# A change to a kernel

A Trainium2 kernel in raw Bass. Each change is traced through the code before it is run; then its result is given, and at the end why.

## The inputs

From the reference program:

~~~python
kernel_name = 'mk_decoder_postln_d4_seqx_r8_5c126a'
~~~

The reference program's inputs, by name, type and shape:

~~~text
x: float32 [8, 128, 128]
ctx_768: float32 [8, 77, 96]
mask_BxS_bf1: bool [8, 128]
mask_BxS2_bf1: bool [8, 77]
L0_attn_Wq: float32 [128, 128]
L0_attn_Wk: float32 [128, 128]
L0_attn_Wv: float32 [128, 128]
L0_xattn_Wq: float32 [128, 1024]
L0_xattn_Wk: float32 [96, 1024]
L0_xattn_Wv: float32 [96, 1024]
L0_xattn_Wo: float32 [1024, 128]
L0_xattn_bo: float32 [128]
L0_ffn_W1: float32 [128, 512]
L0_ffn_b1: float32 [512]
L0_ffn_A1: float32 [3, 128, 8]
L0_ffn_B1: float32 [3, 8, 512]
L0_ffn_R1: float32 [128, 3]
L0_ffn_W2: float32 [512, 128]
L0_ffn_b2: float32 [128]
L0_ffn_A2: float32 [3, 512, 8]
L0_ffn_B2: float32 [3, 8, 128]
L0_ffn_R2: float32 [512, 3]
L1_attn_qkv_w: float32 [384, 128]
L1_attn_qkv_b: float32 [384]
L1_attn_proj_w: float32 [128, 128]
L1_attn_proj_b: float32 [128]
L1_xattn_Wq: float32 [128, 1024]
L1_xattn_Wk: float32 [96, 1024]
L1_xattn_Wv: float32 [96, 1024]
L1_xattn_Wo: float32 [1024, 128]
L1_xattn_bo: float32 [128]
L1_ffn_clip_x: float32 [1]
L1_ffn_clip_down: float32 [1]
L1_ffn_w_gate: float32 [352, 128]
L1_ffn_w_up: float32 [352, 128]
L1_ffn_w_down: float32 [128, 352]
L2_attn_Wq: float32 [128, 128]
L2_attn_Wk: float32 [128, 128]
L2_attn_Wv: float32 [256, 128]
L2_attn_Wg: float32 [256, 128]
L2_attn_Wo: float32 [128, 256]
L2_attn_g_norm_w: float32 [64]
L2_xattn_Wq: float32 [128, 128]
L2_xattn_Wk: float32 [96, 128]
L2_xattn_Wv: float32 [96, 128]
L2_xattn_W_film_in: float32 [128, 256]
L2_xattn_b_film_in: float32 [256]
L2_xattn_W_film_out: float32 [128, 256]
L2_xattn_b_film_out: float32 [256]
L2_xattn_g_norm_in: float32 [128]
L2_xattn_b_norm_in: float32 [128]
L2_xattn_g_norm_out: float32 [128]
L2_xattn_b_norm_out: float32 [128]
L2_xattn_g_ffn: float32 [128]
L2_xattn_b_ffn: float32 [128]
L2_xattn_W1: float32 [128, 512]
L2_xattn_b1: float32 [512]
L2_xattn_W2: float32 [512, 128]
L2_xattn_b2: float32 [128]
L2_xattn_log_dt: float32 [128]
L2_xattn_A_re: float32 [128, 64]
L2_xattn_A_im: float32 [128, 64]
L2_xattn_C_re: float32 [128, 64]
L2_xattn_C_im: float32 [128, 64]
L2_xattn_D_skip: float32 [128]
L2_xattn_mod_gate: float32 []
L2_ffn_Wg: float32 [16, 128]
L2_ffn_We_gate: float32 [16, 64, 128]
L2_ffn_We_up: float32 [16, 64, 128]
L2_ffn_We_down: float32 [16, 128, 64]
L2_ffn_Ws_gate: float32 [256, 128]
L2_ffn_Ws_up: float32 [256, 128]
L2_ffn_Ws_down: float32 [128, 256]
L2_ffn_Wsg: float32 [1, 128]
L3_attn_wq: float32 [128, 128]
L3_attn_wk: float32 [128, 128]
L3_attn_wv: float32 [128, 128]
L3_attn_wo: float32 [128, 128]
L3_xattn_Wq: float32 [128, 512]
L3_xattn_Wk: float32 [96, 512]
L3_xattn_Wv: float32 [96, 512]
L3_xattn_Wo: float32 [512, 128]
L3_xattn_bo: float32 [128]
L3_ffn_W_r: float32 [128, 128]
L3_ffn_W_k: float32 [128, 128]
L3_ffn_W_v: float32 [128, 128]
L3_ffn_mu_r: float32 [128]
L3_ffn_mu_k: float32 [128]
~~~

## The kernel

This version passes the check below. Parts that the changes do not touch are left out, as marked.

~~~python
from contextlib import ExitStack
import concourse.bass as bass
from concourse import mybir
F32 = mybir.dt.float32
ALU = mybir.AluOpType
ACT = mybir.ActivationFunctionType
AX = mybir.AxisListType.X
B, S, D = 8, 128, 128
SK, DC = 77, 96
SLOTS = range(4)
HALVES = B // len(SLOTS)
GH = 8
# ... lines 13 to 33 left out
LATE = {
# ... lines 35 to 38 left out
    "l2x_maskf": (128, 616), "l2x_tmaskf": (128, 8),
    "l2f_wr": (128, 17), "l2f_gate": (128, 1280), "l2f_up": (128, 1280), "l2f_down": (128, 1280),
    "l2f_sel": (17, 1280),
    "l3a_w": (128, 512), "l3a_wv": (128, 128), "l3a_wo": (128, 128), "l3a_cos": (128, 128),
# ... lines 43 to 49 stand in the diff
COL = {n: i for i, n in enumerate([
    "l0x_bo", "l1x_bo", "l3x_bo", "l1a_bp", "clip_x", "clip_down", "g_in", "b_in", "g_ffn", "b_ffn",
    "g_out", "b_out", "b2", "gate", "mu_r", "mu_k", "log_dt", "d_skip"])}
LOAD_ORDER = [
    ["cols", "l0a_w", "ident", "center", "mean", "ones_row"],
    ["l0x_wq", "l0x_wk", "l0x_wv", "l0x_wo"],
    ["l0f_ar1", "l0f_w1", "l0f_b1", "l0f_ar2", "l0f_w2", "l0f_b2"],
# ... lines 57 to 63 stand in the diff
    ["l3x_wq", "l3x_wk", "l3x_wv", "l3x_wo"],
    ["l3f_w"],
]
LOAD_NAMES = ["l0a", "l0x", "l0f", "l1a", "l1x", "l1f", "l2a", "l2x", "l2f", "l3a", "l3x", "l3f"]
LOAD_LAST = ["l2f", "l3a", "l3x", "l3f"]
def st_norm(p):
    return f"pe:{p}cent act:{p}sq pe:{p}var act:{p}lnv act:{p}rstd dve:{p}x".split()
# ... lines 71 to 103 left out
def st_film():
    top = [f"dve:l2x.{n}{r}" for r in range(TOP_K // 8) for n in ("top", "cut")]
    return ["pe:l2x.qk", "pe:l2x.v", "act:l2x.qc", "dve:l2x.kc", "pe:l2x.scores", "dve:l2x.vc", "dve:l2x.scaled",
            "pool:l2x.work", *top, *"""dve:l2x.nmax act:l2x.exp dve:l2x.picked dve:l2x.sum
            dve:l2x.rsum dve:l2x.rmean dve:l2x.probs dve:l2x.mean pe:l2x.meanT act:l2x.meanTc pe:l2x.ct act:l2x.ctc
# ... lines 109 to 115 stand in the diff
    steps = """pe:l2f.route dve:l2f.nmax act:l2f.exp act:l2f.expw dve:l2f.w1 dve:l2f.w dve:l2f.top dve:l2f.two
        dve:l2f.cut dve:l2f.sel dve:l2f.sum dve:l2f.rsum dve:l2f.gates pe:l2f.gT act:l2f.gTc""".split()
    for g in range(5):
        steps += [f"pe:l2f.gu{g}", f"act:l2f.silu{g}", f"dve:l2f.u{g}", f"dve:l2f.hw{g}"]
# ... lines 120 to 129 left out
class Events:
# ... lines 131 to 139 left out
        self.last = {}
    def rank(self, name):
        return self.ranks[name]
    def value(self, eng, n, s):
        return (n + s // 4 * self.total[eng]) * (16 if eng == "sp" else 1)
    def after(self, name, s):
        eng, n = self.where[name]
        return self.sems[eng][s % 4], self.value(eng, n, s)
    def done(self, name, s):
        eng, n = self.where[name]
        assert self.last.get((eng, s), 0) == n - 1, f"{name} is out of order"
        self.last[eng, s] = n
        return self.sems[eng][s % 4], 16 if eng == "sp" else 1
# ... lines 153 to 168 left out
class Memory:
    def __init__(self, nc, ctx):
        def sb(name, shape):
            return ctx.enter_context(nc.sbuf_tensor(name, shape, F32))
# ... lines 173 to 180 left out
        self.toeplitz = self.early[:, :].rearrange("p (d t) -> p d t", d=D)
        self.x_all = sb("x_all", [128, B, S])
        self.ctx_all = sb("ctx_all", [DC, B, SK])
        self.carried = sb("carried", [128, B, 384])
        self.work = sb("work", [128, 4, 3176])
        self.y = HALVES * [sb(f"y{s}", [128, S]) for s in SLOTS]
        self.sq = HALVES * [sb(f"sq{s}", [128, S]) for s in SLOTS]
        self.rstd = HALVES * [sb(f"rstd{s}", [128, S]) for s in SLOTS]
        self.x = [self.x_all[:, b, :] for b in range(B)]
        self.ctx = [self.ctx_all[:, b, :] for b in range(B)]
# ... lines 191 to 203 stand in the diff
        mm, tr = nc.tensor.matmul, nc.tensor.transpose
        V = nc.vector
        G = nc.gpsimd
        ident = W["ident"]
        loaded = {n: ctx.enter_context(nc.semaphore(f"loaded_{n}")) for n in ["inputs", *LOAD_NAMES]}
        count = {n: 16 * len(g) for n, g in zip(LOAD_NAMES, LOAD_ORDER)}
        count["inputs"] = 16 * 2
# ... lines 211 to 217 stand in the diff
        nums = [q.num for v in sems.values() for q in v]
        cleared = range(min(nums), max(nums) + 1)
        assert len(cleared) == len(nums)
        def A(s):
            return M.ps[s][:, 0, :]
        def Bk(s):
            return M.ps[s][:, 1, :]
        def wk(s, a, n, rows=128):
            return M.work[0:rows, s % 4, a:a + n]
        def sm(s, a, n, rows=128):
            return M.small[s][0:rows, a:a + n]
        def bc(ap, shape):
            return ap.broadcast_to(shape)
# ... lines 231 to 240 left out
        def norm_pe(pe, E, s, p, y):
            yield E.rank(p + "cent")
            pe.wait_ge(*E.after(y, s))
            mm(A(s)[:, 0:128], W["center"], M.y[s][:, :], start=True, stop=True).then_inc(*E.done(p + "cent", s))
            yield E.rank(p + "var")
            pe.wait_ge(*E.after(p + "sq", s))
            mm(A(s)[:, 128:256], W["mean"], M.sq[s][:, :], start=True, stop=True).then_inc(*E.done(p + "var", s))
# ... lines 248 to 261 left out
        def l0a_pe(pe, E, s):
# ... lines 263 to 276 left out
            tr(Bk(s)[:, 128:256], wk(s, 384, 128), ident).then_inc(*E.done("l0a.probsT", s))
# ... lines 278 to 281 left out
        def l0a_act(act, E, s):
            yield E.rank("l0a.qkv")
            act.wait_ge(*E.after("l0a.proj", s))
            act_fn(wk(s, 0, 384), A(s)[:, 0:384], ACT.Copy).then_inc(*E.done("l0a.qkv", s))
# ... lines 286 to 291 left out
            act_fn(wk(s, 512, 128), Bk(s)[:, 128:256], ACT.Copy).then_inc(*E.done("l0a.probsTc", s))
        def l0a_dve(dve, E, s):
            yield E.rank("l0a.max")
            dve.wait_ge(*E.after("l0a.logits", s))
            V.tensor_reduce(sm(s, 0, 1), Bk(s)[:, 0:128], AX, ALU.max, negate=True).then_inc(*E.done("l0a.max", s))
# ... lines 297 to 306 left out
        def cross_pe(pe, E, s, p, heads, x):
# ... lines 308 to 356 left out
            pe.wait_ge(*E.after(f"{p}.{heads // GH - 1}.out", s))
# ... lines 358 to 362 left out
        def cross_act(act, E, s, p, heads):
            for g in range(heads // GH):
# ... lines 365 to 367 left out
                act_fn(wk(s, 0, 512), A(s), ACT.Copy).then_inc(*E.done(q + "qc", s))
                yield E.rank(q + "vc")
                act.wait_ge(*E.after(q + "v", s))
                act_fn(wk(s, 1024, 512, SK), A(s)[0:SK, :], ACT.Copy).then_inc(*E.done(q + "vc", s))
# ... lines 372 to 377 left out
                act_fn(wk(s, 0, 512, SK), A(s)[0:SK, :], ACT.Copy).then_inc(*E.done(q + "probsTa", s))
                yield E.rank(q + "out")
                act.wait_ge(*E.after(q + "av", s))
                act_fn(wk(s, 2152 + g * 512, 512), A(s), ACT.Copy).then_inc(*E.done(q + "out", s))
        def cross_dve(dve, E, s, p, heads):
            for g in range(heads // GH):
# ... lines 384 to 391 left out
                V.tensor_reduce(r3(sm(s, 0, GH), 2), scores, AX, ALU.max).then_inc(*E.done(q + "max", s))
# ... lines 393 to 399 left out
                V.tensor_reduce(sm(s, 8, GH), r3(probs, GH), AX, ALU.add).then_inc(*E.done(q + "sum", s))
# ... lines 401 to 418 left out
        def mole_pe(pe, E, s, x):
            if s == 0:
                pe.wait_ge(loaded["l0f"], count["l0f"])
            for k, chunks, at in (("1", 1, 0), ("2", 4, 128)):
# ... lines 423 to 426 left out
                for c in range(chunks):
                    src = M.x[s][:, :] if k == "1" else wk(s, 160 + c * 128, 128)
# ... lines 429 to 432 left out
                tr(Bk(s)[0:25, 256:384], wk(s, 0, 25), ident).then_inc(*E.done(q + "zT", s))
# ... lines 434 to 447 left out
        def mole_act(act, E, s):
            for k in "12":
# ... lines 450 to 457 left out
                act_fn(wk(s, 32, 128, 25), Bk(s)[0:25, 256:384], ACT.Copy).then_inc(*E.done(q + "zTc", s))
# ... lines 459 to 462 left out
        def mole_dve(dve, E, s, x):
            for k in "12":
# ... lines 465 to 469 left out
                V.tensor_reduce(sm(s, 0, 1), gz[:, 24:27], AX, ALU.max, negate=True).then_inc(*E.done(q + "max", s))
# ... lines 471 to 516 left out
        def flow_act(act, E, s):
# ... lines 518 to 532 left out
            act_fn(wk(s, 1152, 256), A(s)[:, 0:256], ACT.Copy).then_inc(*E.done("l1a.kvTc", s))
        def flow_dve(dve, E, s, x):
# ... lines 535 to 542 left out
            V.tensor_reduce(sm(s, 0, 2), r3(wk(s, 0, 256), 2), AX, ALU.add).then_inc(*E.done("l1a.sums", s))
# ... lines 544 to 559 left out
            V.tensor_reduce(sm(s, 4, 2), r3(wk(s, 640, 256), 2), AX, ALU.add).then_inc(*E.done("l1a.sums2", s))
# ... lines 561 to 577 left out
            V.tensor_reduce(sm(s, 8, 1), wk(s, 896, 128), AX, ALU.max, negate=True).then_inc(*E.done("l1a.srcmax", s))
# ... lines 579 to 586 left out
            V.tensor_scalar(sm(s, 10, 1), sm(s, 9, 1), 1.0 / S, None, ALU.mult).then_inc(*E.done("l1a.srcn", s))
# ... lines 588 to 617 left out
        def ffn_up_dve(dve, E, s):
# ... lines 619 to 631 left out
            V.tensor_tensor(M.carried[:, s, :], wk(s, 128, 384), Bk(s)[:, 0:384], ALU.mult).then_inc(*E.done("l1f.h", s))
# ... lines 633 to 658 left out
        def ret_pe(pe, E, s, x):
# ... lines 660 to 668 left out
            mm(Bk(s), M.x[s][:, :], W["l2a_vg"], start=True, stop=True).then_inc(*E.done("l2a.vg", s))
# ... lines 670 to 682 left out
            tr(A(s)[:, 128:256], wk(s, 2432, 128), ident).then_inc(*E.done("l2a.ogT", s))
# ... lines 684 to 688 left out
        def ret_act(act, E, s):
            yield E.rank("l2a.vgc")
            act.wait_ge(*E.after("l2a.vg", s))
            act_fn(wk(s, 768, 512), Bk(s), ACT.Copy).then_inc(*E.done("l2a.vgc", s))
# ... lines 693 to 706 left out
            act_fn(wk(s, 2560, 256), A(s)[:, 0:256], ACT.Copy).then_inc(*E.done("l2a.ogTc", s))
# ... lines 708 to 722 left out
        def ret_dve(dve, E, s, x):
# ... lines 724 to 728 left out
            V.tensor_tensor(wk(s, 1280, 512), A(s), W["l2a_decay"], ALU.mult).then_inc(*E.done("l2a.decayed", s))
            yield E.rank("l2a.ms")
            dve.wait_ge(*E.after("l2a.sq", s))
            V.tensor_reduce(sm(s, 0, 4), r3(wk(s, 1792, 256), 4), AX, ALU.add).then_inc(*E.done("l2a.ms", s))
# ... lines 733 to 744 left out
        def ret_pool(pool, E, s):
# ... lines 746 to 755 left out
            G.tensor_tensor(wk(s, 2048, 256), wk(s, 2048, 256), W["l2a_gn"], ALU.mult).then_inc(*E.done("l2a.gw", s))
        def film_pe(pe, E, s, x):
# ... lines 758 to 762 left out
            mm(A(s)[:, 128:128 + SK], W["l2x_wk"], M.ctx[s][:, :], start=True, stop=True).then_inc(*E.done("l2x.qk", s))
            yield E.rank("l2x.v")
            mm(Bk(s)[0:SK, 0:128], M.ctx[s][:, :], W["l2x_wv"], start=True, stop=True).then_inc(*E.done("l2x.v", s))
# ... lines 766 to 771 left out
            pe.wait_ge(*E.after("l2x.mean", s))
            tr(Bk(s)[0:SK, 128:256], wk(s, 1308, SK), ident).then_inc(*E.done("l2x.meanT", s))
# ... lines 774 to 785 left out
            yield E.rank("l2x.cent")
            mm(Bk(s)[:, 0:128], W["center"], M.x[s][:, :], start=True, stop=True).then_inc(*E.done("l2x.cent", s))
            yield E.rank("l2x.var")
            pe.wait_ge(*E.after("l2x.sq", s))
# ... lines 790 to 796 stand in the diff
            act_fn(wk(s, 0, 128), A(s)[:, 0:128], ACT.Copy).then_inc(*E.done("l2x.qc", s))
            yield E.rank("l2x.exp")
            act.wait_ge(*E.after("l2x.nmax", s))
            for h in range(4):
# ... lines 801 to 804 left out
            act_fn(wk(s, 1385, 128, SK), Bk(s)[0:SK, 128:256], ACT.Copy).then_inc(*E.done("l2x.meanTc", s))
            yield E.rank("l2x.ctc")
            act.wait_ge(*E.after("l2x.ct", s))
            act_fn(wk(s, 1513, 128), Bk(s)[:, 256:384], ACT.Copy).then_inc(*E.done("l2x.ctc", s))
# ... lines 809 to 823 left out
            act.wait_ge(*E.after("l2x.uT", s))
            act_fn(M.carried[:, s, 0:128], A(s)[:, 0:128], ACT.Copy)\
                .then_inc(*E.done("l2x.usave", s))
        def film_dve(dve, E, s):
# ... lines 828 to 839 left out
            V.scalar_tensor_tensor(r3(wk(s, 384, 4 * SK), 4), r3(A(s)[:, 0:4 * SK], 4), 32 ** -0.5,
                                   bc(mask, [128, 4, SK]), ALU.mult, ALU.add).then_inc(*E.done("l2x.scaled", s))
            for r in range(TOP_K // 8):
                yield E.rank(f"l2x.top{r}")
                dve.wait_ge(*E.after("l2x.work" if r == 0 else f"l2x.cut{r - 1}", s))
# ... lines 845 to 863 left out
            V.tensor_reduce(sm(s, 80, 4), r3(wk(s, 1000, 4 * SK), 4), AX, ALU.add).then_inc(*E.done("l2x.sum", s))
# ... lines 865 to 878 left out
            V.tensor_reduce(wk(s, 1308, SK), wk(s, 1000, 4 * SK).rearrange("p (h k) -> p k h", h=4), AX, ALU.add)\
                .then_inc(*E.done("l2x.mean", s))
# ... lines 881 to 885 left out
            V.tensor_scalar(wk(s, 2153, 128), wk(s, 2153, 128), M.col("g_in"), M.col("b_in"), ALU.mult, ALU.add)\
                .then_inc(*E.done("l2x.modm", s))
            yield E.rank("l2x.mod0")
            dve.wait_ge(*E.after("l2x.modm", s))
            dve.wait_ge(*E.after("l2x.filmc", s))
            V.scalar_tensor_tensor(wk(s, 2281, 128), wk(s, 1641, 128), 1.0, wk(s, 2153, 128), ALU.add, ALU.mult)\
# ... lines 892 to 905 stand in the diff
            for j in range(4):
                c = slice(j * 128, j * 128 + 128)
                mm(Bk(s)[:, c], W["l2x_w1"][:, c], wk(s, 640, 128), start=True, stop=False)
                last = mm(Bk(s)[:, c], W["l2x_b1"][:, c], W["ones_row"], start=False, stop=True)
            last.then_inc(*E.done("l2y.w1", s))
            yield E.rank("l2y.w2")
            pe.wait_ge(*E.after("l2y.gelu", s))
# ... lines 913 to 915 left out
            last.then_inc(*E.done("l2y.w2", s))
            yield from norm_pe(pe, E, s, "l2ym.", "l2y.t")
        def film_out_act(act, E, s):
            yield from norm_act(act, E, s, "l2yn.")
            yield E.rank("l2y.gelu")
            act.wait_ge(*E.after("l2y.w1", s))
            act_fn(wk(s, 768, 512), Bk(s), ACT.Gelu).then_inc(*E.done("l2y.gelu", s))
# ... lines 923 to 930 stand in the diff
            V.tensor_tensor(wk(s, 384, 128), wk(s, 384, 128), M.carried[:, s, 256:384], ALU.add)\
                .then_inc(*E.done("l2y.mod", s))
            yield E.rank("l2y.xt")
            dve.wait_ge(*E.after("l2y.mod", s))
            V.tensor_tensor(M.y[s][:, :], wk(s, 384, 128), M.x[s][:, :], ALU.add).then_inc(*E.done("l2y.xt", s))
            yield E.rank("l2yn.x")
            dve.wait_ge(*E.after("l2yn.rstd", s))
            V.tensor_tensor(wk(s, 512, 128), A(s)[:, 0:128], M.rstd[s][:, :], ALU.mult).then_inc(*E.done("l2yn.x", s))
            yield E.rank("l2y.h")
            dve.wait_ge(*E.after("l2yn.x", s))
            V.tensor_scalar(wk(s, 640, 128), wk(s, 512, 128), M.col("g_ffn"), M.col("b_ffn"), ALU.mult, ALU.add)\
                .then_inc(*E.done("l2y.h", s))
            yield E.rank("l2y.t")
            dve.wait_ge(*E.after("l2y.w2", s))
            V.scalar_tensor_tensor(M.y[s][:, :], A(s)[:, 0:128], M.col("b2"), M.y[s][:, :], ALU.add, ALU.add)\
                .then_inc(*E.done("l2y.t", s))
# ... lines 947 to 951 left out
            V.tensor_scalar(wk(s, 512, 128), wk(s, 512, 128), M.col("g_out"), M.col("b_out"), ALU.mult, ALU.add)\
                .then_inc(*E.done("l2y.xg", s))
            yield E.rank("l2y.y")
            dve.wait_ge(*E.after("l2y.xg", s))
            V.tensor_tensor(M.y[s][:, :], wk(s, 512, 128), M.x[s][:, :], ALU.add).then_inc(*E.done("l2y.y", s))
        def moe_pe(pe, E, s, x):
# ... lines 958 to 964 left out
            tr(Bk(s)[0:17, 0:128], sm(s, 44, 17), ident).then_inc(*E.done("l2f.gT", s))
# ... lines 966 to 981 left out
        def moe_act(act, E, s):
# ... lines 983 to 989 left out
            act_fn(wk(s, 0, 128, 17), Bk(s)[0:17, 0:128], ACT.Copy).then_inc(*E.done("l2f.gTc", s))
# ... lines 991 to 994 left out
        def moe_dve(dve, E, s, x):
# ... lines 996 to 1000 left out
            V.tensor_reduce(sm(s, 80, 1), A(s)[:, 0:16], AX, ALU.max, negate=True).then_inc(*E.done("l2f.nmax", s))
# ... lines 1002 to 1022 left out
            V.tensor_reduce(sm(s, 81, 1), sm(s, 44, 16), AX, ALU.add).then_inc(*E.done("l2f.sum", s))
# ... lines 1024 to 1041 left out
        def l3a_pe(pe, E, s, x):
# ... lines 1043 to 1057 left out
            tr(Bk(s)[:, 256:384], wk(s, 896, 128), ident).then_inc(*E.done("l3a.probsT", s))
# ... lines 1059 to 1064 left out
        def l3a_act(act, E, s):
            yield E.rank("l3a.v")
            act.wait_ge(*E.after("l3a.proj", s))
            act_fn(wk(s, 768, 128), Bk(s)[:, 0:128], ACT.Copy).then_inc(*E.done("l3a.v", s))
# ... lines 1069 to 1074 left out
            act_fn(wk(s, 1024, 128), Bk(s)[:, 256:384], ACT.Copy).then_inc(*E.done("l3a.probsTc", s))
            yield E.rank("l3a.out")
            act.wait_ge(*E.after("l3a.av", s))
            act_fn(wk(s, 1152, 128), Bk(s)[:, 384:512], ACT.Copy).then_inc(*E.done("l3a.out", s))
        def l3a_dve(dve, E, s, x):
# ... lines 1080 to 1084 left out
            V.tensor_reduce(sm(s, 0, 1), Bk(s)[:, 128:256], AX, ALU.max).then_inc(*E.done("l3a.max", s))
            yield E.rank("l3a.nmax")
            dve.wait_ge(*E.after("l3a.max", s))
            V.tensor_scalar(sm(s, 1, 1), sm(s, 0, 1), -D ** -0.5, None, ALU.mult).then_inc(*E.done("l3a.nmax", s))
# ... lines 1089 to 1145 left out
        def store_pe(pe, E, s, x):
            yield E.rank("out.T")
            pe.wait_ge(*E.after(x, s))
            tr(A(s)[:, 256:384], M.x[s][:, :], ident).then_inc(*E.done("out.T", s))
        def store_act(act, E, s):
            yield E.rank("out.c")
            act.wait_ge(*E.after("out.T", s))
            act_fn(M.sq[s][:, :], A(s)[:, 256:384], ACT.Copy).then_inc(*E.done("out.c", s))
        def store_sp(sp, E, s):
            yield E.rank("out.stored")
            sp.wait_ge(*E.after("out.c", s))
# ... lines 1157 to 1159 left out
            sp.wait_ge(*E.after("out.stored", s))
        low = sum(c for n, (_, c) in LATE.items() if n.startswith(("l2a", "l2x")))
        T = M.late[:, low:low + sum(LATE[n][1] for g in LOAD_LAST for n in LOAD_ORDER[LOAD_NAMES.index(g)])]
        zpow = T[:, 0:2048].rearrange("p (b c n) -> p b c n", b=16, c=2)
        upow = T[:, 2048:3072].rearrange("p (a c n) -> p a c n", a=8, c=2)
        prod = [T[:, 3072 + 2048 * k:5120 + 2048 * k].rearrange("p (b m) -> p b m", b=16) for k in range(2)]
        q_raw = T[:, 7168:8320]
        T = M.carried[:, :, :].rearrange("p a b -> p (a b)")
# ... lines 1168 to 1174 stand in the diff
            n, clock, pace = [0], [-5.0], [0.5]
            def link(ins):
                n[0] += 1
                ins.then_inc(prep_dve, 1)
                clock[0] += pace[0] if clock[0] >= 0 else 0.01
                stands.append(clock[0])
                yield clock[0]
                dve.wait_ge(prep_dve, n[0])
            yield clock[0]
            tt, ts = V.tensor_tensor, V.tensor_scalar
# ... lines 1185 to 1191 stand in the diff
            yield from link(ts(tmp[:, 2, :], tmp[:, 1, :], 1.0 / TWO_PI, ROUND, ALU.mult, ALU.add))
            yield from link(ts(tmp[:, 2, :], tmp[:, 2, :], ROUND, None, ALU.subtract))
            yield from link(V.scalar_tensor_tensor(tmp[:, 3, :], tmp[:, 2, :], -TWO_PI_HI, tmp[:, 1, :], ALU.mult, ALU.add))
            yield from link(V.scalar_tensor_tensor(tmp[:, 3, :], tmp[:, 2, :], TWO_PI_HI - TWO_PI, tmp[:, 3, :], ALU.mult, ALU.add))
# ... lines 1196 to 1206 left out
            def cmul(out, a, b, m):
# ... lines 1208 to 1212 left out
                yield from link(tt(parts[3], a[1], b[0], ALU.mult))
                tt(out[0], parts[0], parts[1], ALU.subtract)
                yield from link(tt(out[1], parts[2], parts[3], ALU.add))
            def one(v):
# ... lines 1217 to 1228 stand in the diff
            zm = tmp[:, 14:16, :]
            yield from link(ts(zm[:, 0, :], z[:, 0, :], 1.0, None, ALU.subtract))
            yield from link(V.tensor_copy(zm[:, 1, :], z[:, 1, :]))
            yield from cmul(one(tmp[:, 16:18, :]), one(ssm[:, 2:4, :]), one(zm), 1)
            conj = tmp[:, 18:20, :]
            V.tensor_copy(conj[:, 0, :], ssm[:, 0, :])
            ts(conj[:, 1, :], ssm[:, 1, :], -1.0, None, ALU.mult)
            yield from link(tt(tmp[:, 20:22, :], ssm[:, 0:2, :], ssm[:, 0:2, :], ALU.mult))
# ... lines 1237 to 1247 stand in the diff
            yield from link(ts(upow[:, :, 1, :], upow[:, :, 1, :], -1.0, None, ALU.mult))
            marks["upow"] = n[0]
# ... lines 1250 to 1258 stand in the diff
            c = COL["mu_r"]
            ts(M.omu[:, :], W["cols"][:, c:c + 2], -1.0, 1.0, ALU.mult, ALU.add)
            ts(W["l2x_maskf"], M.masks[:, 0:B * SK], 1.0, 1e30, ALU.subtract, ALU.mult)
            yield from link(V.tensor_copy(W["l2x_tmaskf"], M.masks[:, B * SK:]))
# ... lines 1263 to 1281 left out
        def prep_act_steps(act):
            yield -5
            act.wait_ge(loaded["l0a"], count["l0a"])
            act_fn(tmp[:, 39, 0:1], M.col("log_dt"), ACT.Exp).then_inc(prep_act, 1)
            yield -1
            act.wait_ge(prep_dve, marks["angles"])
            act_fn(tmp[:, 5, :], tmp[:, 0, :], ACT.Exp).then_inc(prep_act, 1)
            act_fn(tmp[:, 6, :], tmp[:, 3, :], ACT.Sin).then_inc(prep_act, 1)
            act_fn(tmp[:, 7, :], tmp[:, 4, :], ACT.Sin).then_inc(prep_act, 1)
        def prep_pool_steps(pool):
            for a in range(8):
                yield stands[marks["upow"] + a - 1] - 0.5 * (SUM_PACE if a else 0)
                pool.wait_ge(prep_dve, marks["upow"])
                if a >= 2:
                    pool.wait_ge(prep_dve, marks["upow"] + a - 1)
# ... lines 1297 to 1305 stand in the diff
            ["dve:xmax"])
        with nc.Block() as block:
            @block.vector
            def _(dve):
                def program(s):
                    yield from l0a_dve(dve, E, s)
                    yield from norm_dve(dve, E, s, "n0a.")
                    yield from cross_dve(dve, E, s, "l0x", 16)
                    yield from norm_dve(dve, E, s, "n0x.")
                    yield from mole_dve(dve, E, s, "n0x.x")
                    yield from norm_dve(dve, E, s, "n0f.")
                    yield from flow_dve(dve, E, s, "n0f.x")
                    yield from norm_dve(dve, E, s, "n1a.")
                    yield from cross_dve(dve, E, s, "l1x", 16)
                    yield from norm_dve(dve, E, s, "n1x.")
                    yield E.rank("xmax")
                    dve.wait_ge(*E.after("n1x.x", s))
                    V.tensor_reduce(M.maxima[:, s:s + 1], M.x[s][:, :], AX, ALU.max,
                                    apply_absolute_value=True).then_inc(*E.done("xmax", s))
                E.staggered(dve, program, prep_dve_steps(dve))
            @block.scalar
            def _(act):
                table["exp_ln"] = False
                def program(s):
                    yield from l0a_act(act, E, s)
                    yield from norm_act(act, E, s, "n0a.")
                    yield from cross_act(act, E, s, "l0x", 16)
                    yield from norm_act(act, E, s, "n0x.")
                    yield from mole_act(act, E, s)
                    yield from norm_act(act, E, s, "n0f.")
                    yield from flow_act(act, E, s)
                    yield from norm_act(act, E, s, "n1a.")
                    yield from cross_act(act, E, s, "l1x", 16)
                    yield from norm_act(act, E, s, "n1x.")
                E.staggered(act, program, prep_act_steps(act))
            @block.gpsimd
            def _(pool):
                def program(s):
                    yield from cross_pool(pool, E, s, "l0x", 16)
                    yield from cross_pool(pool, E, s, "l1x", 16)
                E.staggered(pool, program, prep_pool_steps(pool))
            @block.tensor
            def _(pe):
                def program(s):
                    yield from l0a_pe(pe, E, s)
                    yield from norm_pe(pe, E, s, "n0a.", "l0a.y")
                    yield from cross_pe(pe, E, s, "l0x", 16, "n0a.x")
                    yield from norm_pe(pe, E, s, "n0x.", "l0x.y")
                    yield from mole_pe(pe, E, s, "n0x.x")
                    yield from norm_pe(pe, E, s, "n0f.", "l0f.y")
                    yield from flow_pe(pe, E, s, "n0f.x")
                    yield from norm_pe(pe, E, s, "n1a.", "l1a.y")
                    yield from cross_pe(pe, E, s, "l1x", 16, "n1a.x")
                    yield from norm_pe(pe, E, s, "n1x.", "l1x.y")
                E.staggered(pe, program)
            @block.sync
            def _(sp):
                sp.dma_start(ssm, dram["ssm"]).then_inc(ssm_in, 16)
                sp.dma_start(M.x_all[:, :, :], dram["xT"]).then_inc(loaded["inputs"], 16)
                for n, names in zip(LOAD_NAMES, LOAD_ORDER):
                    for w in names if n not in LOAD_LAST else []:
                        sp.dma_start(W[w], dram[w]).then_inc(loaded[n], 16)
                    if n == "l0a":
                        sp.dma_start(M.ctx_all[:, :, :], dram["ctxT"]).then_inc(loaded["inputs"], 16)
                    if n == "l1x":
                        sp.dma_start(M.masks[:, :], dram["masks"]).then_inc(masks_in, 16)
        nc.all_engine_barrier(sems_to_clear=cleared)
        def quant_scale(at, clip, out_at):
            mx, cur = M.maxima, M.small[0]
            dve_step, act_step, pool_step, pe_step = chain
            with nc.Block() as block:
# ... lines 1377 to 1384 stand in the diff
                    if out_at == 16:
                        for v in range(9):
                            last = tr(M.ps[v // 3][:, 0, v % 3 * 128:v % 3 * 128 + 128],
                                      q_raw[:, v * 128:v * 128 + 128], ident)
                        last.then_inc(pe_step, 1)
                @block.scalar
                def _(act):
                    nc.scalar.activation(cur[:, 0:1], M.col(clip), ACT.Exp, scale=-1.0).then_inc(act_step, 1)
                    if out_at == 16:
                        act.wait_ge(pe_step, 1)
                        for k, name in enumerate(("l1f_gateT", "l1f_upT", "l1f_downT")):
                            nc.scalar.activation(W[name], M.ps[k][:, 0, 0:384], ACT.Copy).then_inc(act_step, 1)
                @block.gpsimd
                def _(pool):
                    pool.wait_ge(dve_step, 1)
                    G.partition_all_reduce(cur[:, 2:3], cur[:, 1:2], 128, bass.bass_isa.ReduceOp.max)\
                        .then_inc(pool_step, 1)
                @block.vector
                def _(dve):
                    V.tensor_reduce(cur[:, 1:2], mx[:, at:at + 8], AX, ALU.max).then_inc(dve_step, 1)
                    dve.wait_ge(act_step, 1)
                    V.tensor_scalar(cur[:, 3:4], cur[:, 0:1], 1.0, None, ALU.add).then_inc(dve_step, 1)
                    dve.wait_ge(dve_step, 2)
                    V.reciprocal(cur[:, 4:5], cur[:, 3:4]).then_inc(dve_step, 1)
                    dve.wait_ge(dve_step, 3)
                    dve.wait_ge(pool_step, 1)
                    V.tensor_scalar(mx[:, out_at:out_at + 1], cur[:, 2:3], cur[:, 4:5], 1.0 / QMAX, ALU.mult, ALU.mult)\
                        .then_inc(dve_step, 1)
                    dve.wait_ge(dve_step, 4)
                    V.reciprocal(mx[:, out_at + 1:out_at + 2], mx[:, out_at:out_at + 1]).then_inc(dve_step, 1)
            nc.all_engine_barrier(sems_to_clear=cleared)
        quant_scale(0, "clip_x", 16)
        E = Events(sems, SKEW["B"], st_ffn_up())
        with nc.Block() as block:
            @block.sync
            def _(sp):
                for n in LOAD_LAST:
                    for w in LOAD_ORDER[LOAD_NAMES.index(n)]:
                        sp.dma_start(W[w], dram[w]).then_inc(loaded[n], 16)
            @block.tensor
            def _(pe):
                def program(s):
                    yield from ffn_up_pe(pe, E, s)
                E.staggered(pe, program)
            @block.scalar
            def _(act):
                table["exp_ln"] = False
                def program(s):
                    yield from ffn_up_act(act, E, s)
                E.staggered(act, program)
            @block.vector
            def _(dve):
                def program(s):
                    yield from ffn_up_dve(dve, E, s)
                E.staggered(dve, program)
        nc.all_engine_barrier(sems_to_clear=cleared)
        quant_scale(8, "clip_down", 18)
        E = Events(sems, SKEW["C"], st_ffn_down(), st_norm("n1f."), st_ret(), st_norm("n2a."),
                   st_film())
        with nc.Block() as block:
            @block.tensor
            def _(pe):
                def program(s):
                    yield from ffn_down_pe(pe, E, s)
                    yield from norm_pe(pe, E, s, "n1f.", "l1f.y")
                    yield from ret_pe(pe, E, s, "n1f.x")
                    yield from norm_pe(pe, E, s, "n2a.", "l2a.y")
                    yield from film_pe(pe, E, s, "n2a.x")
                E.staggered(pe, program)
            @block.scalar
            def _(act):
                table["exp_ln"] = False
                def program(s):
                    yield from norm_act(act, E, s, "n1f.")
                    yield from ret_act(act, E, s)
                    yield from norm_act(act, E, s, "n2a.")
                    yield from film_act(act, E, s)
                E.staggered(act, program)
            @block.vector
            def _(dve):
                def program(s):
                    yield from ffn_down_dve(dve, E, s)
                    yield from norm_dve(dve, E, s, "n1f.")
                    yield from ret_dve(dve, E, s, "n1f.x")
                    yield from norm_dve(dve, E, s, "n2a.")
                    yield from film_dve(dve, E, s)
                E.staggered(dve, program)
            @block.gpsimd
            def _(pool):
                def program(s):
                    yield from ret_pool(pool, E, s)
                    yield from film_pool(pool, E, s)
# ... lines 1477 to 1497 stand in the diff
            st_norm("n3a."), st_cross("l3x", 8), st_norm("n3x."), st_mixffn(), st_norm("n3f."), st_store())
        with nc.Block() as block:
            @block.tensor
            def _(pe):
                def program(s):
                    yield from film_out_pe(pe, E, s)
                    yield from norm_pe(pe, E, s, "n2x.", "l2y.y")
                    yield from moe_pe(pe, E, s, "n2x.x")
                    yield from norm_pe(pe, E, s, "n2f.", "l2f.y")
                    yield from l3a_pe(pe, E, s, "n2f.x")
                    yield from norm_pe(pe, E, s, "n3a.", "l3a.y")
                    yield from cross_pe(pe, E, s, "l3x", 8, "n3a.x")
                    yield from norm_pe(pe, E, s, "n3x.", "l3x.y")
                    yield from mixffn_pe(pe, E, s)
                    yield from norm_pe(pe, E, s, "n3f.", "l3f.y")
                    yield from store_pe(pe, E, s, "n3f.x")
                E.staggered(pe, program)
            @block.scalar
            def _(act):
                table["exp_ln"] = False
                def program(s):
                    yield from film_out_act(act, E, s)
                    yield from norm_act(act, E, s, "n2x.")
                    yield from moe_act(act, E, s)
                    yield from norm_act(act, E, s, "n2f.")
                    yield from l3a_act(act, E, s)
                    yield from norm_act(act, E, s, "n3a.")
                    yield from cross_act(act, E, s, "l3x", 8)
                    yield from norm_act(act, E, s, "n3x.")
                    yield from mixffn_act(act, E, s)
                    yield from norm_act(act, E, s, "n3f.")
                    yield from store_act(act, E, s)
                E.staggered(act, program)
            @block.vector
            def _(dve):
                def program(s):
                    yield from film_out_dve(dve, E, s)
                    yield from norm_dve(dve, E, s, "n2x.")
                    yield from moe_dve(dve, E, s, "n2x.x")
                    yield from norm_dve(dve, E, s, "n2f.")
                    yield from l3a_dve(dve, E, s, "n2f.x")
                    yield from norm_dve(dve, E, s, "n3a.")
                    yield from cross_dve(dve, E, s, "l3x", 8)
                    yield from norm_dve(dve, E, s, "n3x.")
                    yield from mixffn_dve(dve, E, s, "n3x.x")
                    yield from norm_dve(dve, E, s, "n3f.")
                E.staggered(dve, program)
            @block.gpsimd
            def _(pool):
                def program(s):
                    yield from rotate_pool(pool, E, s, "l3a.")
                    yield from cross_pool(pool, E, s, "l3x", 8)
                E.staggered(pool, program)
            @block.sync
            def _(sp):
                def program(s):
                    yield from store_sp(sp, E, s)
                E.staggered(sp, program)
        nc.all_engine_barrier(sems_to_clear=cleared)
# ... lines 1557 to 1563 stand in the diff
    ang = (np.arange(S, dtype=f)[None, :] * np.tile(inv, 8)[:, None]).astype(f)
    sign = np.tile(np.repeat(np.array([-1, 1], f), 16), 4)[:, None]
    c["l2a_cos"], c["l2a_sin"] = np.cos(ang), np.sin(ang) * sign
    diff = np.arange(S)[None, :] - np.arange(S)[:, None]
# ... lines 1568 to 1581 left out
def lay_out(np, a):
# ... lines 1583 to 1585 left out
        return np.concatenate(ws, axis=1)
# ... lines 1587 to 1626 left out
    col = {"l0x_bo": "L0_xattn_bo", "l1x_bo": "L1_xattn_bo", "l3x_bo": "L3_xattn_bo", "l1a_bp": "L1_attn_proj_b",
# ... lines 1628 to 1635 left out
def kernel(**inputs):
# ... lines 1637 to 1639 left out
    nc = bacc.Bacc("TRN2", target_bir_lowering=False, num_devices=1)
    arrays = lay_out(np, {k: np.asarray(v) for k, v in inputs.items()})
    arrays.update(constants(np))
    arrays = {k: np.ascontiguousarray(v) for k, v in arrays.items()}
# ... lines 1644 to 1650 stand in the diff
~~~

## The check

Each version is built for the chip and then run in the instruction-level simulator with its race detector on. The run must end, and the outputs must be finite and agree with the reference within bounds. A version can fail by a data race, a semaphore race, a deadlock, NaN or inf, wrong values, a read of memory that it has not written, or a refusal by the build. The simulator fills memory that was never written with NaN and refuses most reads of bytes that still belong to an earlier tile. The race detector takes semaphore waits and drains, with what follows from them, as order. Queue order serves between TensorE's matmuls and transposes, except in the row-tile case below; on another engine it does not order a compute instruction's write after an earlier compute instruction's read, whatever the distance. It also counts as data races, when nothing orders them, two engines on one PSUM bank and 32-partition quadrant, reads included; two matmuls from different row tiles of one tiling mode into one bank and quadrant; and two Pool instructions in which different Q7 cores both read or both write the same 16 partitions, the cores being counted from each operand's start partition. A wait on an engine's compute instruction covers its earlier compute instructions. Most reads of SBUF or PSUM bytes last written under another tensor's name are refused, padding included.

## Change 1, to the kernel above

~~~diff
--- before.py
+++ after.py
@@ -43,7 +43,7 @@
     "l3a_sin": (128, 128),
     "l3x_wq": (128, 512), "l3x_wk": (96, 512), "l3x_wv": (96, 512), "l3x_wo": (128, 512),
     "l3f_w": (128, 384),
-    "ident": (128, 128), "anti": (128, 128), "center": (128, 128), "mean": (128, 128),
+    "ident": (128, 128), "center": (128, 128), "mean": (128, 128),
     "ones_row": (1, 128), "cols": (128, 24), "heads": (128, 4), "l1f_downT": (128, 384),
 }
 ON_CHIP = {"l1f_gateT", "l1f_upT", "l1f_downT", "l2x_maskf", "l2x_tmaskf"}
@@ -57,7 +57,7 @@
     ["l1a_w", "l1a_wp", "l1a_brow", "l1a_block"],
     ["l1x_wq", "l1x_wk", "l1x_wv", "l1x_wo"],
     ["l1f_gate", "l1f_up", "l1f_down"],
-    ["heads", "anti", "l2a_w", "l2a_vg", "l2a_wo", "l2a_cos", "l2a_sin", "l2a_decay", "l2a_gn"],
+    ["heads", "l2a_w", "l2a_vg", "l2a_wo", "l2a_cos", "l2a_sin", "l2a_decay", "l2a_gn"],
     ["l2x_wq", "l2x_wk", "l2x_wv", "l2x_film", "l2x_filmb", "l2x_w1", "l2x_b1", "l2x_w2"],
     ["l2f_wr", "l2f_gate", "l2f_up", "l2f_down", "l2f_sel"],
     ["l3a_w", "l3a_wv", "l3a_wo", "l3a_cos", "l3a_sin"],
@@ -109,7 +109,7 @@
             pe:l2x.film act:l2x.filmc pe:l2x.cent act:l2x.sq pe:l2x.var act:l2x.lnv act:l2x.rstd
             dve:l2x.x1 dve:l2x.modm dve:l2x.mod0 dve:l2x.mod pe:l2x.uT act:l2x.usave""".split()]
 def st_film_out():
-    return """pe:l2y.yT dve:l2y.modm dve:l2y.mod dve:l2y.xt""".split() + st_norm("l2yn.") \
+    return """dve:l2y.modm dve:l2y.mod dve:l2y.xt""".split() + st_norm("l2yn.") \
         + "dve:l2y.h pe:l2y.w1 act:l2y.gelu pe:l2y.w2 dve:l2y.t".split() + st_norm("l2ym.") \
         + ["dve:l2y.xg", "dve:l2y.y"]
 def st_moe():
@@ -191,13 +191,13 @@
         self.small = HALVES * [sb(f"small{s}", [128, 96]) for s in SLOTS]
         self.eps = sb("eps", [128, 4])
         self.maxima = sb("maxima", [128, 2 * B + 16])
-        self.krev = sb("krev", [128, 256])
+        self.taps = sb("taps", [128, 2 * S - 1])
         self.omu = sb("omu", [128, 2])
         self.masks = ctx.enter_context(nc.sbuf_tensor("masks", [128, B * SK + B], mybir.dt.uint8))
         self.ps = HALVES * [ctx.enter_context(nc.psum_tensor(f"ps{s}", [128, 2, 512], F32)) for s in SLOTS]
     def col(self, name):
         return self.w["cols"][:, COL[name]:COL[name] + 1]
-def build(nc, dram, out, krev_dram):
+def build(nc, dram, out, taps_dram, y_dram):
     with ExitStack() as ctx:
         M = Memory(nc, ctx)
         W = M.w
@@ -211,7 +211,9 @@
         ssm_in = ctx.enter_context(nc.semaphore("ssm_in"))
         masks_in = ctx.enter_context(nc.semaphore("masks_in"))
         prep_dve, prep_act, prep_pool = (ctx.enter_context(nc.semaphore(f"prep_{e}")) for e in ("dve", "act", "pool"))
-        krev_stored = ctx.enter_context(nc.semaphore("krev_stored"))
+        taps_stored = ctx.enter_context(nc.semaphore("taps_stored"))
+        y_stored = ctx.enter_context(nc.semaphore("y_stored"))
+        y_back = ctx.enter_context(nc.semaphore("y_back"))
         toeplitz_loaded = ctx.enter_context(nc.semaphore("toeplitz_loaded"))
         sems = {e: [ctx.enter_context(nc.semaphore(f"{e}_done{s}")) for s in SLOTS]
                 for e in ("pe", "act", "dve", "pool", "sp")}
@@ -790,7 +792,7 @@
             mm(Bk(s)[:, 128:256], W["mean"], M.sq[s][:, :], start=True, stop=True).then_inc(*E.done("l2x.var", s))
             yield E.rank("l2x.uT")
             pe.wait_ge(*E.after("l2x.mod", s))
-            tr(A(s)[:, 0:128], wk(s, 2281, 128), ident).then_inc(*E.done("l2x.uT", s))
+            tr(A(s)[:, 0:128], wk(s, 2409, 128), ident).then_inc(*E.done("l2x.uT", s))
         def film_act(act, E, s):
             yield E.rank("l2x.qc")
             act.wait_ge(*E.after("l2x.qk", s))
@@ -892,14 +894,13 @@
                 .then_inc(*E.done("l2x.mod0", s))
             yield E.rank("l2x.mod")
             dve.wait_ge(*E.after("l2x.mod0", s))
-            V.tensor_tensor(wk(s, 2281, 128), wk(s, 2281, 128), wk(s, 1769, 128), ALU.add).then_inc(*E.done("l2x.mod", s))
+            V.tensor_tensor(wk(s, 2409, 128)[:, ::-1], wk(s, 2281, 128), wk(s, 1769, 128), ALU.add)\
+                .then_inc(*E.done("l2x.mod", s))
         def film_pool(pool, E, s):
             yield E.rank("l2x.work")
             pool.wait_ge(*E.after("l2x.scaled", s))
             G.tensor_copy(wk(s, 692, 4 * SK), wk(s, 384, 4 * SK)).then_inc(*E.done("l2x.work", s))
         def film_out_pe(pe, E, s):
-            yield E.rank("l2y.yT")
-            mm(A(s)[:, 0:128], M.carried[:, s, 0:128], W["anti"], start=True, stop=True).then_inc(*E.done("l2y.yT", s))
             yield from norm_pe(pe, E, s, "l2yn.", "l2y.xt")
             yield E.rank("l2y.w1")
             pe.wait_ge(*E.after("l2y.h", s))
@@ -923,8 +924,8 @@
             yield from norm_act(act, E, s, "l2ym.")
         def film_out_dve(dve, E, s):
             yield E.rank("l2y.modm")
-            dve.wait_ge(*E.after("l2y.yT", s))
-            V.scalar_tensor_tensor(wk(s, 384, 128), M.carried[:, s, 128:256], 1.0, A(s)[:, 0:128], ALU.add, ALU.mult)\
+            V.scalar_tensor_tensor(wk(s, 384, 128), M.carried[:, s, 128:256], 1.0, M.carried[:, s, 0:128],
+                                   ALU.add, ALU.mult)\
                 .then_inc(*E.done("l2y.modm", s))
             yield E.rank("l2y.mod")
             dve.wait_ge(*E.after("l2y.modm", s))
@@ -1168,7 +1169,7 @@
         ssm = T[:, 0:256].rearrange("p (v n) -> p v n", v=4)
         tmp = T[:, 256:256 + 2560].rearrange("p (v n) -> p v n", n=64)
         chain = [sems[e][0] for e in ("dve", "act", "pool", "pe")]
-        START, SUM_PACE = 4, 8
+        START, SUM_PACE = 10, 8
         marks = {}
         stands = []
         def prep_dve_steps(dve):
@@ -1185,7 +1186,7 @@
             V.memset(M.eps[:, 0:1], LN_EPS)
             V.memset(M.eps[:, 2:3], -FLOW_EPS)
             V.memset(M.eps[:, 3:4], 0.0)
-            yield from link(V.memset(M.krev[:, 128:256], 0.0))
+            yield from link(V.memset(M.taps[:, 0:127], 0.0))
             dve.wait_ge(ssm_in, 16)
             dve.wait_ge(prep_act, 1)
             yield from link(ts(tmp[:, 0:2, :], ssm[:, 0:2, :], tmp[:, 39, 0:1], None, ALU.mult))
@@ -1217,12 +1218,12 @@
                 return v[:, 0:1, :], v[:, 1:2, :]
             def many(v, m):
                 return tuple(bc(q, [128, m, 64]) for q in one(v))
-            V.memset(zpow[:, 15, 0, :], 1.0)
-            yield from link(V.memset(zpow[:, 15, 1, :], 0.0))
+            V.memset(zpow[:, 0, 0, :], 1.0)
+            yield from link(V.memset(zpow[:, 0, 1, :], 0.0))
             base, spare = z, tmp[:, 10:12, :]
             for m in (1, 2, 4, 8):
-                old = zpow[:, 16 - m:16, :, :]
-                new = zpow[:, 16 - 2 * m:16 - m, :, :]
+                old = zpow[:, 0:m, :, :]
+                new = zpow[:, m:2 * m, :, :]
                 yield from cmul((new[:, :, 0, :], new[:, :, 1, :]), (old[:, :, 0, :], old[:, :, 1, :]), many(base, m), m)
                 yield from cmul(one(spare), one(base), one(base), 1)
                 base, spare = spare, (base if m > 1 else tmp[:, 12:14, :])
@@ -1237,11 +1238,11 @@
             yield from cmul(one(tmp[:, 22:24, :]), one(tmp[:, 16:18, :]), one(conj), 1)
             yield from link(tt(tmp[:, 24, :], tmp[:, 20, :], tmp[:, 21, :], ALU.add))
             yield from link(V.reciprocal(tmp[:, 24, :], tmp[:, 24, :]))
-            yield from link(V.scalar_tensor_tensor(upow[:, 7, :, :], tmp[:, 22:24, :], 2.0, bc(tmp[:, 24:25, :], [128, 2, 64]),
+            yield from link(V.scalar_tensor_tensor(upow[:, 0, :, :], tmp[:, 22:24, :], 2.0, bc(tmp[:, 24:25, :], [128, 2, 64]),
                                         ALU.mult, ALU.mult))
             for m in (1, 2, 4):
-                old = upow[:, 8 - m:8, :, :]
-                new = upow[:, 8 - 2 * m:8 - m, :, :]
+                old = upow[:, 0:m, :, :]
+                new = upow[:, m:2 * m, :, :]
                 yield from cmul((new[:, :, 0, :], new[:, :, 1, :]), (old[:, :, 0, :], old[:, :, 1, :]), many(base, m), m)
                 yield from cmul(one(spare), one(base), one(base), 1)
                 base, spare = spare, base
@@ -1250,9 +1251,9 @@
             pace[0] = SUM_PACE
             for a in range(8):
                 dve.wait_ge(prep_pool, a + 1)
-                yield from link(V.tensor_reduce(M.krev[:, 16 * a:16 * a + 16], prod[a % 2], AX, ALU.add))
-            yield from link(tt(M.krev[:, 127:128], M.krev[:, 127:128], M.col("d_skip"), ALU.add))
-            marks["krev"] = n[0]
+                yield from link(V.tensor_reduce(M.taps[:, 127 + 16 * a:143 + 16 * a], prod[a % 2], AX, ALU.add))
+            yield from link(tt(M.taps[:, 127:128], M.taps[:, 127:128], M.col("d_skip"), ALU.add))
+            marks["taps"] = n[0]
             pace[0] = 1
             yield clock[0] + 1
             dve.wait_ge(masks_in, 16)
@@ -1297,9 +1298,9 @@
                 u = upow[:, a, :, :].rearrange("p c n -> p (c n)").rearrange("p (a m) -> p a m", a=1)
                 G.tensor_tensor(prod[a % 2], zpow[:, :, :, :].rearrange("p b c n -> p b (c n)"),
                                 bc(u, [128, 16, 128]), ALU.mult).then_inc(prep_pool, 1)
-            yield stands[marks["krev"] - 1]
-            pool.wait_ge(prep_dve, marks["krev"])
-            pool.dma_start(krev_dram, M.krev[:, :]).then_inc(krev_stored, 16)
+            yield stands[marks["taps"] - 1]
+            pool.wait_ge(prep_dve, marks["taps"])
+            pool.dma_start(taps_dram, M.taps[:, :]).then_inc(taps_stored, 16)
         E = Events(sems, SKEW["A"],
             st_l0a(), st_norm("n0a."), st_cross("l0x", 16), st_norm("n0x."), st_mole(),
             st_norm("n0f."), st_flow(), st_norm("n1a."), st_cross("l1x", 16), st_norm("n1x."),
@@ -1377,8 +1378,8 @@
                 @block.sync
                 def _(sp):
                     if out_at == 18:
-                        sp.wait_ge(krev_stored, 16)
-                        src = bass.AP(krev_dram.tensor, 0, [[1, 128], [256, 128], [1, 128]])
+                        sp.wait_ge(taps_stored, 16)
+                        src = bass.AP(taps_dram.tensor, 0, [[1, S], [2 * S - 1, D], [1, S]])
                         sp.dma_start(M.toeplitz, src).then_inc(toeplitz_loaded, 16)
                 @block.tensor
                 def _(pe):
@@ -1477,21 +1478,39 @@
                 E.staggered(pool, program)
         nc.all_engine_barrier(sems_to_clear=cleared)
         dve_step, act_step, pool_step, pe_step = chain
+        y_rows = M.work[:, :, :].rearrange("p a b -> p (a b)")[:, 0:32 * S]
         with nc.Block() as block:
             @block.tensor
             def _(pe):
                 pe.wait_ge(toeplitz_loaded, 16)
-                for bank in range(2):
-                    for d in range(64 * bank, 64 * bank + 64):
-                        last = mm(M.ps[0][:, bank, d % 64 * B:d % 64 * B + B], M.toeplitz[:, d, :],
-                                  M.carried[:, :, d], start=True, stop=True)
+                for bank in range(8):
+                    for j in range(4):
+                        for g in range(4):
+                            d = 32 * g + 4 * bank + j
+                            last = mm(M.ps[bank // 2][32 * g:32 * g + B, bank % 2, j * 128:j * 128 + 128],
+                                      M.carried[:, :, d], M.toeplitz[:, d, :], start=True, stop=True)
                     last.then_inc(pe_step, 1)
             @block.vector
             def _(dve):
-                for bank in range(2):
+                for bank in range(0, 8, 2):
                     dve.wait_ge(pe_step, bank + 1)
-                    V.tensor_copy(M.carried[:, :, 64 * bank:64 * bank + 64],
-                                  M.ps[0][:, bank, :].rearrange("p (d b) -> p b d", b=B)).then_inc(dve_step, 1)
+                    V.tensor_copy(y_rows[:, bank * 512:bank * 512 + 512], M.ps[bank // 2][:, 0, :]).then_inc(dve_step, 1)
+            @block.scalar
+            def _(act):
+                for bank in range(1, 8, 2):
+                    act.wait_ge(pe_step, bank + 1)
+                    nc.scalar.activation(y_rows[:, bank * 512:bank * 512 + 512], M.ps[bank // 2][:, 1, :], ACT.Copy)\
+                        .then_inc(act_step, 1)
+            @block.sync
+            def _(sp):
+                sp.wait_ge(dve_step, 4)
+                sp.wait_ge(act_step, 4)
+                for g in range(4):
+                    sp.dma_start(y_dram[:, 32 * g:32 * g + 32, :].rearrange("b d t -> b (d t)"),
+                                 y_rows[32 * g:32 * g + B, :]).then_inc(y_stored, 16)
+                sp.wait_ge(y_stored, 16 * 4)
+                sp.dma_start(M.carried[:, :, 0:S], y_dram.rearrange("b d t -> d b t")).then_inc(y_back, 16)
+                sp.wait_ge(y_back, 16)
         nc.all_engine_barrier(sems_to_clear=cleared)
         E = Events(sems, SKEW["E"],
             st_film_out(), st_norm("n2x."), st_moe(), st_norm("n2f."), st_l3a(),
@@ -1557,7 +1576,7 @@
 def constants(np):
     f = np.float32
     eye = np.eye(128, dtype=f)
-    c = {"ident": eye, "anti": eye[::-1], "center": eye - f(1 / 128), "mean": np.full((128, 128), 1 / 128, f),
+    c = {"ident": eye, "center": eye - f(1 / 128), "mean": np.full((128, 128), 1 / 128, f),
          "ones_row": np.ones((1, 128), f), "heads": np.kron(np.eye(4, dtype=f), np.ones((32, 1), f)),
          "l1a_block": np.kron(np.eye(16, dtype=f), np.ones((8, 8), f))}
     inv = (1.0 / 10000.0 ** (np.arange(0, 32, 2, dtype=f) / f(32))).astype(f)
@@ -1644,7 +1663,8 @@
     dram = {k: nc.dram_tensor("in_" + k, v.shape, mybir.dt.from_np(v.dtype), kind="ExternalInput").ap()
             for k, v in arrays.items()}
     out = nc.dram_tensor("out", (B, S, D), F32, kind="ExternalOutput").ap()
-    krev_dram = nc.dram_tensor("krev_by_row", (128, 256), F32, kind="Internal").ap()
-    build(nc, dram, out, krev_dram)
+    taps_dram = nc.dram_tensor("taps_by_channel", (D, 2 * S - 1), F32, kind="Internal").ap()
+    y_dram = nc.dram_tensor("conv_output", (B, D, S), F32, kind="Internal").ap()
+    build(nc, dram, out, taps_dram, y_dram)
     r = run(nc, [{"in_" + k: v for k, v in arrays.items()}], core_ids=[0])
     return r.results[0]["out"]
~~~

### Trace

1. Hunks in order.
- `LATE`, `LOAD_ORDER`, `constants`: `anti` removed; `count["l2a"]` follows `len(g)`.
- `st_film_out`: step `pe:l2y.yT` removed.
- `Memory`, `build`: `krev` [128,256] becomes `taps` [128,255]; semaphores `taps_stored`, `y_stored`, `y_back`, declared before `sems`, so outside `cleared`.
- `film_pe`, `film_dve`: `l2x.mod` writes `wk(s, 2409, 128)[:, ::-1]`; `l2x.uT` reads it.
- `film_out_pe`, `film_out_dve`: the `anti` matmul and its wait go; `l2y.modm` reads `M.carried[:, s, 0:128]`.
- Prep: `START` 10; memset `taps[:, 0:127]`; `zpow`, `upow` ascending; reductions into `taps[:, 127:255]`.
- Toeplitz load: row pitch 255.
- Convolution block: 128 matmuls over all eight banks, copies by VectorE and ScalarE into `y_rows`, round trip through `y_dram`.
- `kernel`: `taps_dram` (128,255), `y_dram` (8,128,128).

2. Are all taps written and in order? `zpow[:, b]` is z^b: m=1 writes slot 1, m=2 slots 2:4, m=8 slots 8:16. After four squarings `base` is z^16, so `upow[:, a]` carries z^(16a). The reduction for a=0 fills columns 127:143, a=4 fills 191:207, a=7 fills 239:255. Column 127+k holds tap K[k], columns 0:127 are zero, and `d_skip` lands on K[0]. All 255 columns are written before `pool.wait_ge(prep_dve, marks["taps"])` passes. The count of `link` calls is unchanged, and `marks` still index correctly. `START` is used in lines left out; the printed uses of the clock only set issue order.

3. Toeplitz load. toeplitz[p, d, t] = flat[p + 255d + t] = taps[d, p+t]. The largest index is 127 + 255·127 + 127 = 32639, the last of 128·255 = 32640 elements. `sp.wait_ge(taps_stored, 16)` precedes the read, and `taps_stored` is not cleared at barriers.

4. Convolution values. `l2x.mod` writes rev[d, j] = u[d, 127−j]; the transpose and `l2x.usave` give carried[p, s, d] = u[d, 127−p]. The matmul takes lhsT `M.carried[:, :, d]` [128,8] and rhs `M.toeplitz[:, d, :]` [128,128], so out[b, t] = Σ_p u_b[d,127−p]·taps[d,p+t]. With t' = 127−p the tap index is 127+(t−t'), which is K[t−t'] for t ≥ t' and zero otherwise. That is the causal convolution. The old path gave y[d, t] after `anti`; the new load `"b d t -> d b t"` gives carried[d, b, t], the same layout that `l2y.modm` multiplied.

5. Is `wk(s, 2409, 128)` free? It spans 2409:2537, below 3176. The printed film regions nearest below it are 1641, 1769, 2153:2281 and 2281:2409, none overlapping. Earlier printed users in block C, such as `wk(s, 2432, 128)` read by `l2a.ogT`, lie upstream in the same item's wait chain, through `n2a.x`. For s=4 on the slot of s=0, the reader is `l2x.uT` of s=0; the order comes from `E.staggered`, which is left out. `pe.wait_ge(*E.after("l2x.mod", s))` covers the read. The Trainium skill, page "VectorE: DVE Perf Modes", names step −1 among unit steps, and the output overlaps neither input.

6. PSUM placement. `ps[bank // 2][:, bank % 2]` runs over eight distinct banks. Bank 0, j=0 gives d = 0, 32, 64, 96; bank 3, j=2, g=1 gives d=46; bank 7, j=3, g=3 gives d=127. Outputs start at partitions 0, 32, 64, 96, all legal column tiles. Operands start at partition 0 with K=128, so every matmul is one row tile and queue order serves. Each is `start=True, stop=True`, so cleared bits harm no sum. VectorE reads bank 0 after `pe_step >= 1`, ScalarE bank 1 after 2, bank 7 after 8; TensorE is by then only on later banks, and the two readers never share a bank.

7. Which PSUM bytes do the copies read? The matmuls write partitions 0:8, 32:40, 64:72 and 96:104 only. `V.tensor_copy(..., M.ps[bank // 2][:, 0, :])` and the ScalarE copy read all 128 partitions by 512 columns. Were partitions 8:32 and the like ever written? Each bank is A(s) or Bk(s) of a slot, under the same name `ps{s}`. In block C `V.tensor_tensor(wk(s, 1280, 512), A(s), W["l2a_decay"], ...)` reads the whole of A(s), and `mm(Bk(s), M.x[s][:, :], W["l2a_vg"], ...)` writes the whole of Bk(s), M=128 and N=512, for every slot. Later printed writes cover parts with finite results. So the spare partitions hold written, stale, finite values, ordered by the barrier. They go to `y_rows` and no further, since the stores take `32 * g:32 * g + B`.

8. `y_rows`. It is 4096 columns of the flattened `work` (4·3176 = 12704), same tensor name. Column bank·512 + j·128 + t equals (4·bank+j)·128 + t, matching `(d t)` for local d in 0:32 of `y_dram[:, 32g:32g+32, :]`. The two engines write disjoint SBUF column ranges. Could block E need the overwritten `work`? Its printed first accesses write before reading: `wk(s, 384, 128)`, then 512, 640, 768; film state travels in `carried`.

9. Semaphores. The four step semaphores are zero after the barrier. `sp.wait_ge(dve_step, 4)` and `sp.wait_ge(act_step, 4)` are full counts. Four stores share `y_stored` and only the full 64 is awaited; the Trainium skill, page "DMA: Bandwidth & Descriptors", warns against partial counts on a shared semaphore. Together the stores write every element of `y_dram` once. The load overwrites `carried[:, :, 0:128]`, which TensorE reads: `act_step` 4 follows `pe_step >= 8`, which sits on the last matmul, so all reads are complete. `sp.wait_ge(y_back, 16)` precedes the barrier. Both SBUF-side patterns step partitions in dim 0 only, with contiguous last dims.

10. Removed step. With `l2y.yT` goes one wait, `dve.wait_ge(*E.after("l2y.yT", s))`. For s<4 the barrier orders everything. For s=4, `l2y.modm` now writes `wk(4, 384, 128)`, the slot of s=0, with no wait of its own, and `l2y.xt` rewrites `M.y[4]`, which is `M.y[0]`. The old first step `l2y.yT` wrote A(s) with no printed wait either, so the guard for slot reuse was never in these functions; it lies in `E.staggered` or `Events`, left out. `program(s)` is generic, and block A already opens ScalarE, VectorE and TensorE programs through it. The first VectorE read of A(s) is now `l2yn.x`, behind `l2yn.rstd`, and `l2yn.cent` waits on `l2y.xt`. Both SBUF inputs of `l2y.modm` start at partition 0.

11. Weighing. The values trace to the same causal convolution, banks are disjoint between engines, and each DMA has a full-count wait. The riskiest new access is the whole-bank copy over partitions the convolution leaves untouched, closed by the earlier full-bank use such as `mm(Bk(s), M.x[s][:, :], W["l2a_vg"], ...)`. Next is the wait-free `l2y.modm` for s ≥ 4, which depends on unprinted lines, then the reversed output view. No printed line shows a fault, so the forecast is a pass.

Verdict before the run: it passes the check (chance of passing: 66 in 100).

### Result

The version passed the check.

## Why change 1 passed

A near version read memory that it had not written, or went out of bounds:

~~~text
RuntimeError: Attempt to read data for sbuf tensor taps (id: 30) accessed memory that's partially uninitialized
~~~

From that version to this one:

~~~diff
--- before.py
+++ after.py
@@ -192,5 +192,5 @@
         self.eps = sb("eps", [128, 4])
         self.maxima = sb("maxima", [128, 2 * B + 16])
-        self.taps = sb("taps", [128, 256])
+        self.taps = sb("taps", [128, 2 * S - 1])
         self.omu = sb("omu", [128, 2])
         self.masks = ctx.enter_context(nc.sbuf_tensor("masks", [128, B * SK + B], mybir.dt.uint8))
@@ -1380,5 +1380,5 @@
                     if out_at == 18:
                         sp.wait_ge(taps_stored, 16)
-                        src = bass.AP(taps_dram.tensor, 0, [[1, 128], [256, 128], [1, 128]])
+                        src = bass.AP(taps_dram.tensor, 0, [[1, S], [2 * S - 1, D], [1, S]])
                         sp.dma_start(M.toeplitz, src).then_inc(toeplitz_loaded, 16)
                 @block.tensor
@@ -1664,5 +1664,5 @@
             for k, v in arrays.items()}
     out = nc.dram_tensor("out", (B, S, D), F32, kind="ExternalOutput").ap()
-    taps_dram = nc.dram_tensor("kernel_by_row", (128, 256), F32, kind="Internal").ap()
+    taps_dram = nc.dram_tensor("taps_by_channel", (D, 2 * S - 1), F32, kind="Internal").ap()
     y_dram = nc.dram_tensor("conv_output", (B, D, S), F32, kind="Internal").ap()
     build(nc, dram, out, taps_dram, y_dram)
~~~

The most fragile place is the store `pool.dma_start(taps_dram, M.taps[:, :])`, which reads every column of `taps`. The writers are `V.memset(M.taps[:, 0:127], 0.0)`, columns 0 to 126, and eight reductions into `M.taps[:, 127 + 16 * a:143 + 16 * a]`, columns 127 to 254, with the `d_skip` add rewriting column 127. That is 127 + 128 = 255 columns. `sb("taps", [128, 2 * S - 1])` allocates exactly 255, so the store reads only written bytes.

The near version allocated `[128, 256]` under the same writers, so column 255 was never written. Its message names `taps` as "partially uninitialized" without naming the instruction; this store is the only printed read that reaches column 255. The rule comes from the check and the message: a DMA's read of unwritten SBUF, as in this store, is refused, even when the value is never used, and the Toeplitz load reaches only column p + t ≤ 254. The old `krev` of 256 columns was safe because the memset covered 128:256 and the reductions 0:128.

The row pitch `2 * S - 1` in the access pattern and the shape of `taps_dram` follow the new width; the largest index is 127 + 255·127 + 127 = 32639 of 32640 elements. Behaviour on the chip: not run.

The trace in hindsight. Step 2 decided it by counting the written columns of `taps`, 0:127 and 127:255, against the 255 allocated; step 3 confirmed the pitch and the last index. The pass settles, for the simulator, three doubts: the whole-bank copies of step 7 met no unwritten PSUM, the reversed output view of step 5 was built and gave right values, and `l2y.modm` without its wait raised no race. Steps 5 and 10 rested on `E.staggered`, which is left out; step 2 rested on left-out lines for `START`, step 7 inferred the write of A(s) from a printed read, and step 8 saw only part of the last block.

To carry over. When a change shifts the columns at which a staging tile is filled and a DMA stores the tile whole, add up the ranges of all writers against the allocated width. Set the DRAM shape and the row pitch of any hand-built access pattern to that same width.
